# A change to a kernel

A Trainium2 kernel in raw Bass. Each change is traced through the code before it is run; then its result is given, and at the end why.

## The inputs

From the reference program:

~~~python
kernel_name = 'mk_conv_seq_d1_conv_nchw256_r2_2ba782'
_drawn_inputs = setup_inputs
def setup_inputs(seed: int=0):
    np.random.seed(seed)
    _w = jnp.asarray
    def _rec_inputs():
        import jax
        import jax.numpy as jnp
        _gk = jax.random.key(seed)
        x = -0.0002928 + 1 * jax.random.normal(jax.random.fold_in(_gk, 1), (4, 128, 32, 32), jnp.float32)
        return x
    x = _rec_inputs()
    def _L0_conv_setup():
        import jax, jax.numpy as jnp
        import numpy as np
        GN_GROUPS = 8
        GN_EPS = 1e-05
        def _group_norm(x, w, b):
            B, C, H, W = x.shape
            g = x.reshape(B, GN_GROUPS, C // GN_GROUPS, H * W)
            mean = g.mean(axis=(2, 3), keepdims=True)
            var = g.var(axis=(2, 3), keepdims=True)
            g = (g - mean) * jax.lax.rsqrt(var + GN_EPS)
            h = g.reshape(B, C, H * W)
            return h * w[None, :, None] + b[None, :, None]
        key = jax.random.key(seed)
        ks = jax.random.split(key, 11)
        B, C, H, W = (4, 128, 32, 32)
        s = 1.0 / np.sqrt(C)
        inp = {'x': jax.random.normal(ks[0], (B, C, H, W), dtype=jnp.float32), 'gn_w': jnp.ones((C,), jnp.float32), 'gn_b': jnp.zeros((C,), jnp.float32), 'qw': jax.random.normal(ks[1], (C, C), jnp.float32) * s, 'qb': jnp.zeros((C,), jnp.float32), 'kw': jax.random.normal(ks[2], (C, C), jnp.float32) * s, 'kb': jnp.zeros((C,), jnp.float32), 'vw': jax.random.normal(ks[3], (C, C), jnp.float32) * s, 'vb': jnp.zeros((C,), jnp.float32), 'pw': jax.random.normal(ks[4], (C, C), jnp.float32) * s, 'pb': jnp.zeros((C,), jnp.float32)}
        return inp
    _L0_conv_all = _L0_conv_setup()
    _L0_conv_in = {k: v for k, v in _L0_conv_all.items() if k in ('gn_w', 'gn_b', 'qw', 'qb', 'kw', 'kb', 'vw', 'vb', 'pw', 'pb')}
    del _L0_conv_all
    return {'x': x, 'L0_conv_gn_w': _L0_conv_in['gn_w'], 'L0_conv_gn_b': _L0_conv_in['gn_b'], 'L0_conv_qw': _L0_conv_in['qw'], 'L0_conv_qb': _L0_conv_in['qb'], 'L0_conv_kw': _L0_conv_in['kw'], 'L0_conv_kb': _L0_conv_in['kb'], 'L0_conv_vw': _L0_conv_in['vw'], 'L0_conv_vb': _L0_conv_in['vb'], 'L0_conv_pw': _L0_conv_in['pw'], 'L0_conv_pb': _L0_conv_in['pb']}
def setup_inputs(seed=0):
    import zlib
    import numpy as np
    out = dict(_drawn_inputs(seed))
    spreads = {'L0_conv_gn_w': (1.0, 0.2),
     'L0_conv_gn_b': (0.0, 0.1),
     'L0_conv_qb': (0.0, 0.734),
     'L0_conv_kb': (0.0, 0.8),
     'L0_conv_vb': (0.0, 0.1),
     'L0_conv_pb': (0.0, 0.1)}
    factors = {}
    for name, (base, spread) in spreads.items():
        noise = np.random.default_rng([zlib.crc32(name.encode()), seed]).standard_normal(out[name].shape)
        drawn = base * np.exp(spread * noise) if base else spread * noise
        out[name] = jnp.asarray(drawn.astype(out[name].dtype))
    for name, factor in factors.items():
        out[name] = (out[name] * factor).astype(out[name].dtype)
    return out
~~~

## The kernel

This version passes the check below. Parts that the changes do not touch are left out, as marked.

~~~python
from contextlib import ExitStack
import concourse.bass as bass
from concourse import mybir
from concourse.alu_op_type import AluOpType as ALU
F32 = mybir.dt.float32
F32R = mybir.dt.float32r
ACT = mybir.ActivationFunctionType
P = 128
Q = 32
NQ = P // Q
GROUPS = 8
EPS = 1e-5
BANK = 512
GC = 4
VSPLIT = (3, 3, 2)
SETS = (2, 2, 4, 4, 4, 4, 4, 4, 2, 2)
FIRST_UNIT_STEPS = (3, 5, 7, 9)
LAG = 7
def build(nc, x, vectors, weights, out):
    B, C, N = x.shape
    CH = N // P
    KT = N // P
    CQ = GC * Q
    HALVES = N // BANK
    PT = KT // 2
    VP = len(VSPLIT)
    VFIRST = [sum(VSPLIT[:k]) for k in range(VP)]
    SCALE = float(C) ** -0.5
    CPG = C // GROUPS
    STEPS = B * CH
    L = B - 1
    NS = len(SETS)
    LS = NS - 1
    FIRST = [sum(SETS[:k]) for k in range(NS)]
    DIRECT = FIRST[LS]
    SPREAD_BY_DMA = NS - 2
    UW = 2 * CQ
    PN = 2 * P
    PW1 = P + 1
    assert B == 4 and C == P and HALVES == 2 and CH == 8 and KT == CH and sum(VSPLIT) == KT
    with ExitStack() as ctx:
        def sb(name, shape, dt=F32):
            return ctx.enter_context(nc.sbuf_tensor(name, shape, dt))
        def psum(name, shape):
            return ctx.enter_context(nc.psum_tensor(name, shape, F32))
        def sem(name):
            return ctx.enter_context(nc.semaphore(name))
        def set_of(c):
            n = max(k for k in range(NS) if FIRST[k] <= c)
            return n, c - FIRST[n]
        def is_direct(c):
            return c < SETS[0] or c >= DIRECT
        def direct_number(c):
            return c if c < SETS[0] else c - DIRECT + SETS[0]
        def columns(n):
            b, i = FIRST[n] // CH, FIRST[n] % CH
            return b, slice(P * i, P * (i + SETS[n]))
        def divided_in(c):
            for n in range(1, NS):
                last = FIRST[n] - 1
                if c == (FIRST_UNIT_STEPS[last] + (2 if n == 1 else 1) if last < GC else last + LAG + 1):
                    return n - 1
            return None
        w_in = sb("w_in", [P, 4, P])
        QW, KW, PW, VW = range(4)
        cols = sb("cols", [P, 6])
        GNW, GNB, QB, KB, VB, PB = range(6)
        ident = sb("ident", [P, P])
# ... lines 69 to 96 left out
        rden = sb("rden", [P, 2, GC])
        rden_rows = sb("rden_rows", [GC, 2, P])
        rden_bc = sb("rden_bc", [P, 2, BANK])
        xb = sb("xb", [P, B, N])
# ... lines 101 to 104 left out
        row_store = nc.dram_tensor("row_store", [SPREAD_BY_DMA, BANK], F32, kind="Internal").ap()
        S = psum("S", [P, 2, N])
        ACC = psum("ACC", [P, 2, BANK])
        A0 = psum("A0", [P, BANK])
        A1 = psum("A1", [P, BANK])
        sums = [A0[:, 0:PN]] + [ACC[:, n % 2, 0:P * SETS[n]] for n in range(1, LS)] + [S[:, 1, 0:PN]]
        PROD_V, PROD_ROW, PROD_G, PROD_C, PROD_B = 0, P, P + 1, P + 2, P + 3
        product_a = S[:, 0, 0:P]
        x0_loaded = [sem(f"x0_loaded{f}") for f in range(HALVES)]
# ... lines 114 to 118 left out
        cvar_ready, gvar_psum, gvar_ready, rstd_ready = map(sem, ("cvar_ready", "gvar_psum", "gvar_ready", "rstd_ready"))
# ... lines 120 to 123 left out
        g_psum, g_hi_ready, g_lo_ready = map(sem, ("g_psum", "g_hi_ready", "g_lo_ready"))
        v_psum, v_ready, row_ready = map(sem, ("v_psum", "v_ready", "row_ready"))
        xb_ready = sem("xb_ready")
        scores_psum, rowmin_ready, probs_ready, blocks_ready = map(sem, ("scores_psum", "rowmin_ready", "probs_ready", "blocks_ready"))
        moved = [[sem(f"moved{k}_{a}") for a in range(NQ)] for k in range(2)]
        MOVED = 16 * NQ
        part_done = sem("part_done")
        rden_ready, rows_psum, rows_ready, rows_stored = map(sem, ("rden_ready", "rows_psum", "rows_ready", "rows_stored"))
        rows_spread = [sem(f"rows_spread{k}") for k in range(2)]
        bc_psum, bc_ready = map(sem, ("bc_psum", "bc_ready"))
        normed_ready, out_ready, tail_out_ready, stored = map(sem, ("normed_ready", "out_ready", "tail_out_ready", "stored"))
        tp_psum = sem("tp_psum")
        pair_ready = [sem(f"pair_ready{f}") for f in range(HALVES)]
        def moved_view(n):
            return pT[:, n % 2, 0:SETS[n] * N].rearrange("p (a t n) -> p a t n", a=NQ, t=KT)
        def blocks_view(n):
            return blocks[:, n % 2, 0:SETS[n] * N].rearrange("p (j t c q) -> p j t c q", j=NQ, t=KT, c=SETS[n])
        block = ctx.enter_context(nc.Block())
        @block.sync
        def _(sp):
            def move_set(n):
                sp.wait_ge(blocks_ready, FIRST[n + 1] - SETS[0])
                if n > 2:
                    sp.wait_ge(part_done, FIRST[n - 1])
                for a in range(NQ):
                    for j in range(NQ):
                        sp.dma_start(moved_view(n)[Q * j:Q * (j + 1), a].rearrange("p t n -> p (t n)"),
                                     blocks_view(n)[Q * a:Q * (a + 1), j].rearrange("p t c q -> p (t c q)"))\
                          .then_inc(moved[n % 2][a], 16)
            def spread_rows(n):
                sp.wait_ge(rows_ready, n + 1)
                sp.dma_start(row_store[n, 0:P * SETS[n]].rearrange("(c q) -> c q", q=P), rden_rows[0:SETS[n], n % 2, :])\
                  .then_inc(rows_stored, 16)
                sp.wait_ge(rows_stored, 16 * (n + 1))
                if n > 1:
                    sp.wait_ge(out_ready, n - 1)
                sp.dma_start(rden_bc[:, n % 2, 0:P * SETS[n]], row_store[n:n + 1, 0:P * SETS[n]].to_broadcast([P, P * SETS[n]]))\
                  .then_inc(rows_spread[n % 2], 16)
            def store_set(n):
                if n < SPREAD_BY_DMA:
                    sp.wait_ge(out_ready, n + 1)
                else:
                    sp.wait_ge(tail_out_ready, n - SPREAD_BY_DMA + 1)
                b, cs = columns(n)
                sp.dma_start(out[b, :, cs], xb[:, b, cs]).then_inc(stored, 16)
            for f in range(HALVES):
                cs = slice(BANK * f, BANK * (f + 1))
                sp.dma_start(x_sb[:, 0, cs], x[0, :, cs]).then_inc(x0_loaded[f], 16)
            sp.wait_ge(x0_loaded[0], 16)
            sp.dma_start(x_sb[:, 1, :], x[1]).then_inc(x1_loaded, 16)
            sp.dma_start(x_sb[:, 2:B, :], x[2:B].rearrange("b c n -> c b n")).then_inc(xs_loaded, 16)
            spread_rows(0)
            move_set(1)
            spread_rows(1)
            store_set(0)
            for n in range(2, LS - 1):
                move_set(n)
                if n > 2:
                    store_set(n - 2)
                spread_rows(n)
            move_set(LS - 1)
            for n in range(LS - 3, NS):
                store_set(n)
            sp.wait_ge(stored, 16 * NS)
        @block.tensor
        def _(pe):
            def group_deviations(b):
                pe.wait_ge(chan_ready, b + 1)
                if b > 0:
                    pe.wait_ge(gvar_ready, b)
                if b == 2:
                    pe.wait_ge(normed_ready, 1)
                pe.matmul(A0[:, 0:1], deviation[:, :], chan[:, 0:1], start=True, stop=True).then_inc(dmean_psum, 1)
            def group_vars(b):
                pe.wait_ge(cvar_ready, b + 1)
                pe.wait_ge(neg_mean_ready, b + 1)
                pe.matmul(A0[:, 2:3], group_mean[:, :], cvar[:, :], start=True, stop=True).then_inc(gvar_psum, 1)
            def query_key_product():
                pe.wait_ge(w_loaded, 16)
                pe.matmul(product_a, w_in[:, QW, :], w_in[:, KW, :], start=True, stop=True).then_inc(prod_psum, 1)
            def value_products():
# ... lines 205 to 212 left out
                pe.matmul(A1[:, PROD_B:PROD_B + 1], w_in[:, PW, :], cols[:, VB:VB + 1], start=True, stop=True)
                pe.matmul(A1[:, PROD_V:PROD_V + P], w_in[:, VW, :], w_in[:, PW, :], start=True, stop=True).then_inc(prod_psum, 1)
            def keep_warm(n):
                for _ in range(n):
                    pe.matmul(S[:, 0, BANK:BANK + P], ident[:, :], ident[:, :], start=True, stop=True)
            def project_g(b, f):
                to = ACC[:, 0, :] if b == 0 and f == 0 else A1[:, :]
                cs = slice(BANK * f, BANK * (f + 1))
                if b == 0 and f == 0:
                    pe.wait_ge(wa_hi_ready, 1)
                    pe.wait_ge(wa_lo_ready, 1)
                else:
                    pe.wait_ge(v_ready, VP * b if f == 0 else VP * b + 2)
                    pe.wait_ge(row_ready, VP * b if f == 0 else VP * b + 2)
                    if f == 0:
                        pe.wait_ge(rows_ready, 2 * b)
                pe.wait_ge(h_hi_ready, HALVES * b + f + 1)
                pe.matmul(to, wa_hi[:, :], h_hi[:, b % 2, cs], start=True, stop=False)
                pe.matmul(to, wa_lo[:, :], h_hi[:, b % 2, cs], start=False, stop=False)
                if b == 0:
                    pe.wait_ge(h0_lo_ready, f + 1)
                else:
                    pe.wait_ge(h_lo_ready, b)
                pe.matmul(to, wa_hi[:, :], h_lo[:, b % 2, cs], start=False, stop=True).then_inc(g_psum, 1)
            def value_tiles(b, k):
                if b == 0 and k == 0:
                    pe.wait_ge(wpv_ready, 2)
                    pe.wait_ge(bias_ready, 1)
                    pe.wait_ge(h0_ready[0], 1)
                elif k == 0 or k == 2:
                    if b > 0:
                        pe.wait_ge(h_ready, b)
                    pe.wait_ge(g_lo_ready, HALVES * b + 1 + k // 2)
                else:
                    if b == 0 and k == 1:
                        pe.wait_ge(h0_ready[1], 1)
                    pe.wait_ge(v_ready, VP * b + k)
                    pe.wait_ge(row_ready, VP * b + k)
                for u in range(VSPLIT[k]):
                    t = VFIRST[k] + u
                    last = pe.matmul(A1[:, PW1 * u:PW1 * (u + 1)], h[:, P * t:P * (t + 1)], wpv[:, 0:PW1], start=True, stop=True)
                last.then_inc(v_psum, 1)
            def scores(c):
# ... lines 256 to 262 left out
                elif i == 0 or c == 1 or i == GC:
                    half = 2 if i == GC else 1
                    pe.wait_ge(g_hi_ready, HALVES * b + half)
                    pe.wait_ge(g_lo_ready, HALVES * b + half)
                if c > 1:
                    pe.wait_ge(rowmin_ready, c - 1)
# ... lines 269 to 273 left out
                for f in range(HALVES):
                    ks = slice(BANK * f, BANK * (f + 1))
                    last = pe.matmul(S[:, c % 2, ks], g_lo[:, qs], h_hi[:, b % 2, ks], start=False, stop=True)
                last.then_inc(scores_psum, 1)
            def turn_rden(n):
                b = FIRST[n + 1] // CH if n > 1 else 0
                pe.wait_ge(rden_ready, n + 1)
                pe.wait_ge(v_ready, VP * (b + 1))
                pe.wait_ge(row_ready, VP * (b + 1))
                if n > 0:
                    pe.wait_ge(rows_ready, n)
                pe.transpose(A1[0:SETS[n], 0:P], rden[:, n % 2, 0:SETS[n]], ident[:, :]).then_inc(rows_psum, 1)
            def broadcast_rden(n):
                pe.wait_ge(rden_ready, n + 1)
                pe.wait_ge(rowmin_ready, STEPS - 1)
                for c in range(SETS[n]):
                    last = pe.transpose(S[:, 0, BANK * (n % 2) + P * c:BANK * (n % 2) + P * (c + 1)],
                                        rden[:, n % 2, c:c + 1].to_broadcast([P, P]), ident[:, :])
                last.then_inc(bc_psum, 1)
            def direct_unit(n, half):
                if half == 0:
                    for f in range(HALVES):
                        pe.wait_ge(pair_ready[f], 2 if n == 0 else 4)
                    pe.wait_ge(v_ready, VP if n == 0 else VP * B)
                    if n == 0:
                        pe.wait_ge(gvar_ready, 2)
                for t in range(PT * half, PT * (half + 1)):
                    last = pe.matmul(sums[n], v[:, FIRST[n] // CH % 3, t, :], pair_T[:, t].rearrange("p d q -> p (d q)"),
                                     start=(t == 0), stop=(t == KT - 1))
                last.then_inc(part_done, 1)
            def moved_unit(n, u):
                b, size = FIRST[n] // CH, SETS[n]
                a0, width, half = (2 * (u // 2), 2, u % 2) if size == GC else (0, NQ, u)
                if u == 0:
                    pe.wait_ge(v_ready, VP * (b + 1))
                    if n > 2:
                        pe.wait_ge(normed_ready, n - 1)
                    else:
                        for f in range(HALVES):
                            pe.wait_ge(pair_ready[f], 2)
                if half == 0:
                    for a in range(a0, a0 + width):
                        pe.wait_ge(moved[n % 2][a], MOVED * ((n + 1) // 2))
                to = sums[n].rearrange("p (a n) -> p a n", a=NQ)[:, a0:a0 + width]
                for t in range(PT * half, PT * (half + 1)):
                    last = pe.matmul(to, v[:, b % 3, t, :], moved_view(n)[:, a0:a0 + width, t, :], start=(t == 0), stop=(t == KT - 1))
                last.then_inc(part_done, 1)
            def value_unit(m):
                n, u = set_of(m)
                if n in (0, LS):
                    direct_unit(n, u)
                else:
                    moved_unit(n, u)
            def transpose_probs(c):
                k = direct_number(c)
                pe.wait_ge(probs_ready, c + 1)
                for f in range(HALVES):
                    to = (ACC[:, f, :] if c < SETS[0] else (A1, A0)[f])
                    if c == 0:
                        pe.wait_ge(g_lo_ready, HALVES)
                    if c == DIRECT:
                        pe.wait_ge(rows_ready, SPREAD_BY_DMA)
                        pe.wait_ge(gvar_ready, B)
                        pe.wait_ge(part_done, SETS[0])
                    if k > 0:
                        pe.wait_ge(pair_ready[f], k)
                    for w in range(PT):
                        t = PT * f + w
                        last = pe.transpose(to[:, P * w:P * (w + 1)], s_sb[:, c % 3, P * t:P * (t + 1)], ident[:, :])
                    last.then_inc(tp_psum, 1)
            pe.wait_ge(ident_ready, 2)
            keep_warm(9)
# ... lines 346 to 355 left out
            for c in range(STEPS):
# ... lines 357 to 365 left out
                        group_vars(b + 1)
                if i == 2:
                    value_tiles(b, 2)
                if i == 3 and (b == 0 or c > CH):
                    turn_rden(2 * b if b > 0 else 0)
                if i == 5:
                    turn_rden(2 * b + 1)
                if i == 6 and b < L:
                    project_g(b + 1, 0)
                if i == 7 and b < L:
                    value_tiles(b + 1, 0)
                if c > 0 and is_direct(c - 1):
                    transpose_probs(c - 1)
                if c in FIRST_UNIT_STEPS:
                    value_unit(FIRST_UNIT_STEPS.index(c))
                if c >= LAG + GC:
                    value_unit(c - LAG)
            value_unit(STEPS - LAG)
            transpose_probs(STEPS - 1)
            for m in range(STEPS - LAG + 1, FIRST[LS - 1]):
                value_unit(m)
            broadcast_rden(LS - 1)
            broadcast_rden(LS)
            for m in range(FIRST[LS - 1], STEPS):
                value_unit(m)
        @block.scalar
        def _(act):
            def normalize_hi(b, f0, f1):
                act.wait_ge(gshift_ready, b + 1)
                if b > 1:
                    act.wait_ge(scores_psum, CH * (b - 1))
                cs = slice(BANK * f0, BANK * f1)
                act.activation(h_hi[:, b % 2, cs], x_sb[:, b, cs], ACT.Identity, bias=gshift[:, :], scale=gscale[:, :])\
                   .then_inc(h_hi_ready, f1 - f0)
            def normalize(b):
                act.wait_ge(v_psum, VP * b)
                act.activation(h[:, :], x_sb[:, b, :], ACT.Identity, bias=gshift[:, :], scale=gscale[:, :]).then_inc(h_ready, 1)
            def round_g(b, f):
                act.wait_ge(g_psum, HALVES * b + f + 1)
                if b > 0:
                    act.wait_ge(scores_psum, CH * (b - 1) + GC * (f + 1))
                if b == 0 and f == 0:
                    act.wait_ge(g0_lo_first, 1)
                    act.activation(g_hi[:, P:BANK], ACC[:, 0, P:BANK], ACT.Identity, bias=g_bias).then_inc(g_hi_ready, 1)
                    return
                act.activation(g_hi[:, BANK * f:BANK * (f + 1)], A1[:, :], ACT.Identity, bias=g_bias).then_inc(g_hi_ready, 1)
            def round_first_g():
                act.wait_ge(g_psum, 1)
                act.wait_ge(wpv_ready, 1)
                act.activation(g_hi[:, 0:P], ACC[:, 0, 0:P], ACT.Identity, bias=g_bias).then_inc(g0_hi_first, 1)
            def copy_v(b, k):
                act.wait_ge(v_psum, VP * b + k + 1)
                if b > 2:
                    act.wait_ge(part_done, CH * (b - 2))
                n = VSPLIT[k]
                act.copy(v[:, b % 3, VFIRST[k]:VFIRST[k] + n, :],
                         A1[:, 0:PW1 * n].rearrange("p (t c) -> p t c", t=n)[:, :, 0:P]).then_inc(v_ready, 1)
            def exponentials(c):
                n, k = set_of(c)
                act.wait_ge(rowmin_ready, c + 1)
                if n > 1 and k == 0:
                    act.wait_ge(rden_ready, n - 1)
                act.activation(s_sb[:, c % 3, :], s_sb[:, c % 3, :], ACT.Exp, bias=rowmin[:, c % CH:c % CH + 1], scale=-1.0,
                               accum_out=den[:, n % 2, k:k + 1]).then_inc(probs_ready, 1)
            def copy_rows(n):
                act.wait_ge(rows_psum, n + 1)
                if n > 1:
                    act.wait_ge(rows_stored, 16 * (n - 1))
                act.copy(rden_rows[0:SETS[n], n % 2, :], A1[0:SETS[n], 0:P]).then_inc(rows_ready, 1)
            def copy_rden(n):
                act.wait_ge(bc_psum, n - SPREAD_BY_DMA + 1)
                act.wait_ge(out_ready, n - 1)
                act.copy(rden_bc[:, n % 2, 0:PN], S[:, 0, BANK * (n % 2):BANK * (n % 2) + PN]).then_inc(bc_ready, 1)
            def copy_pair(c):
                k = direct_number(c)
                act.wait_ge(tp_psum, HALVES * k + 1)
                if c == DIRECT:
                    act.wait_ge(part_done, SETS[0])
                frm = ACC[:, 0, :] if c < SETS[0] else A1[:, :]
                act.copy(pair_T[:, 0:PT, c % 2, :], frm.rearrange("p (t q) -> p t q", t=PT)).then_inc(pair_ready[0], 1)
            act.dma_start(cols[:, :], vectors).then_inc(cols_loaded, 16)
            act.dma_start(w_in[:, 0:2, :], weights[0:2].rearrange("n a b -> a n b")).then_inc(w_loaded, 16)
# ... lines 448 to 454 left out
            act.wait_ge(prod_psum, 2)
            act.mul(wpv[:, P:P + 3], A1[:, PROD_ROW:PROD_ROW + 3], -SCALE).then_inc(wpv_ready, 1)
            act.copy(wpv[:, 0:P], A1[:, PROD_V:PROD_V + P]).then_inc(wpv_ready, 1)
            act.activation(out_bias[:, :], A1[:, PROD_B:PROD_B + 1], ACT.Identity, bias=cols[:, PB:PB + 1]).then_inc(bias_ready, 1)
            round_first_g()
            round_g(0, 0)
            copy_v(0, 0)
            for c in range(STEPS):
# ... lines 463 to 470 left out
                    normalize_hi(b + 1, 0, HALVES)
                if i == 4 and b < L:
                    normalize(b + 1)
                if i == 4:
                    copy_rows(2 * b if b > 0 else 0)
                if i == 6:
                    copy_rows(2 * b + 1)
                if i == 6 and b < L:
                    round_g(b + 1, 0)
                if i == 7 and b < L:
                    copy_v(b + 1, 0)
                if c > 0 and is_direct(c - 1):
                    copy_pair(c - 1)
                exponentials(c)
            copy_pair(STEPS - 1)
# ... lines 486 to 488 left out
        def _(dve):
            def half_stats(b, f):
                if b == 0:
                    dve.wait_ge(x0_loaded[f], 16)
                else:
                    dve.wait_ge(x1_loaded if b == 1 else xs_loaded, 16)
                    dve.wait_ge(chan_ready, b)
                dve.bn_stats(bn[:, f, :], x_sb[:, b, BANK * f:BANK * (f + 1)]).then_inc(bn_ready, 1)
            def channel_stats(b):
                dve.wait_ge(bn_ready, HALVES * (b + 1))
                if b > 0:
                    dve.wait_ge(dmean_psum, b)
                    dve.wait_ge(cvar_ready, b)
                    dve.wait_ge(neg_mean_ready, b)
                dve.bn_aggr(chan[:, :], bn[:, :, :].rearrange("p a b -> p (a b)")).then_inc(chan_ready, 1)
            def channel_vars(b):
                dve.wait_ge(dmean_psum, b + 1)
                if b > 0:
                    dve.wait_ge(gvar_psum, b)
                    dve.wait_ge(gshift_ready, b)
                dve.scalar_tensor_tensor(cvar[:, :], A0[:, 0:1], A0[:, 0:1], chan[:, 1:2], ALU.mult, ALU.add).then_inc(cvar_ready, 1)
                dve.tensor_tensor(neg_mean[:, :], A0[:, 0:1], chan[:, 0:1], ALU.subtract).then_inc(neg_mean_ready, 1)
            def group_var(b):
                dve.wait_ge(gvar_psum, b + 1)
                if b > 0:
                    dve.wait_ge(rstd_ready, b)
                dve.tensor_scalar(gvar[:, :], A0[:, 2:3], EPS, None, ALU.add).then_inc(gvar_ready, 1)
# ... lines 516 to 526 left out
            def split_h0(f):
                dve.wait_ge(h0_ready[f], 1)
                dve.wait_ge(h_hi_ready, f + 1)
                cs = slice(BANK * f, BANK * (f + 1))
                dve.tensor_tensor(h_lo[:, 0, cs], h[:, cs], h_hi[:, 0, cs].bitcast(F32), ALU.subtract).then_inc(h0_lo_ready, 1)
            def split_g(b, f):
                dve.wait_ge(g_hi_ready, HALVES * b + f + 1)
                cs = slice(BANK * f, BANK * (f + 1))
                if b == 0 and f == 0:
                    dve.scalar_tensor_tensor(g_lo[:, P:BANK], ACC[:, 0, P:BANK], g_bias, g_hi[:, P:BANK].bitcast(F32), ALU.add, ALU.subtract)\
                       .then_inc(g_lo_ready, 1)
                    return
                dve.scalar_tensor_tensor(g_lo[:, cs], A1[:, :], g_bias, g_hi[:, cs].bitcast(F32), ALU.add, ALU.subtract)\
                   .then_inc(g_lo_ready, 1)
            def split_first_g():
                dve.wait_ge(g0_hi_first, 1)
                dve.scalar_tensor_tensor(g_lo[:, 0:P], ACC[:, 0, 0:P], g_bias, g_hi[:, 0:P].bitcast(F32), ALU.add, ALU.subtract)\
                   .then_inc(g0_lo_first, 1)
            def row_terms(b, k):
                n, t0 = VSPLIT[k], VFIRST[k]
                tiles = A1[:, 0:PW1 * n].rearrange("p (t c) -> p t c", t=n)
                dve.wait_ge(v_ready, VP * b + k + 1)
                if b > 1:
                    dve.wait_ge(rowmin_ready, CH * (b - 1))
                dve.tensor_scalar(row_term[:, b % 2, t0:t0 + n], tiles[:, :, P], row_const, None, ALU.add).then_inc(row_ready, 1)
            def drain_scores(c):
                b, i = c // CH, c % CH
                dve.wait_ge(scores_psum, c + 1)
                if i in VFIRST:
                    dve.wait_ge(row_ready, VP * b + VFIRST.index(i) + 1)
                if c > 2:
                    if is_direct(c - 3):
                        dve.wait_ge(tp_psum, HALVES * (direct_number(c - 3) + 1))
                    else:
                        dve.wait_ge(blocks_ready, c - 2 - SETS[0])
                dve.tensor_scalar(s_sb[:, c % 3, :], S[:, c % 2, :], row_term[:, b % 2, i:i + 1], None, ALU.add, ALU.min,
                                  accum_out=rowmin[:, i:i + 1]).then_inc(rowmin_ready, 1)
            def transpose_blocks(c):
                n, k = set_of(c)
                dve.wait_ge(probs_ready, c + 1)
                if n > 2 and k == 0:
                    for a in range(NQ):
                        dve.wait_ge(moved[n % 2][a], MOVED * ((n - 1) // 2))
                dve.transpose(blocks_view(n)[:, :, :, k, :].rearrange("p j t q -> p t j q"),
                              s_sb[:, c % 3, :].rearrange("p (t j q) -> p t j q", t=KT, j=NQ)).then_inc(blocks_ready, 1)
            def invert_denominators(n):
                dve.wait_ge(probs_ready, FIRST[n] + SETS[n])
                if n > 1:
                    dve.wait_ge(rows_psum, n - 1)
                dve.reciprocal(rden[:, n % 2, 0:SETS[n]], den[:, n % 2, 0:SETS[n]]).then_inc(rden_ready, 1)
            def divide(n):
                dve.wait_ge(part_done, FIRST[n] + SETS[n])
                if n < SPREAD_BY_DMA:
                    dve.wait_ge(rows_spread[n % 2], 16 * (n // 2 + 1))
                else:
                    dve.wait_ge(bc_ready, n - SPREAD_BY_DMA + 1)
                by_rden = rden_bc[:, n % 2, 0:P * SETS[n]]
                if n in (0, LS):
                    dve.tensor_tensor(by_rden, sums[n], by_rden, ALU.mult).then_inc(normed_ready, 1)
                else:
                    by_rden = by_rden.rearrange("p (c a q) -> p a c q", c=SETS[n], a=NQ)
                    dve.tensor_tensor(by_rden, sums[n].rearrange("p (a c q) -> p a c q", a=NQ, c=SETS[n]), by_rden, ALU.mult)\
                       .then_inc(normed_ready, 1)
            def add_residual(n):
                b, cs = columns(n)
                dve.wait_ge(normed_ready, n + 1)
                dve.wait_ge(xb_ready, b + 1)
                dve.tensor_tensor(xb[:, b, cs], rden_bc[:, n % 2, 0:P * SETS[n]], xb[:, b, cs], ALU.add).then_inc(tail_out_ready, 1)
            def copy_pair(c):
                k = direct_number(c)
                dve.wait_ge(tp_psum, HALVES * (k + 1))
                if c == DIRECT:
                    dve.wait_ge(part_done, SETS[0])
                frm = ACC[:, 1, :] if c < SETS[0] else A0[:, :]
                dve.tensor_copy(pair_T[:, PT:KT, c % 2, :], frm.rearrange("p (t q) -> p t q", t=PT)).then_inc(pair_ready[1], 1)
            dve.memset(minus_half[:, :], -0.5).then_inc(half_ready, 1)
            half_stats(0, 0)
# ... lines 604 to 624 left out
            for c in range(STEPS):
# ... lines 626 to 632 left out
                if divided_in(c) is not None:
                    divide(divided_in(c))
                drain_scores(c)
                if c > 0 and not is_direct(c - 1):
                    transpose_blocks(c - 1)
                if c in FIRST[1:]:
                    invert_denominators(FIRST.index(c) - 1)
# ... lines 640 to 650 left out
                    half_stats(b + 2, 0)
                    half_stats(b + 2, 1)
                    channel_stats(b + 2)
                if c > 0 and is_direct(c - 1):
                    copy_pair(c - 1)
            invert_denominators(LS)
            copy_pair(STEPS - 1)
            for n in range(SPREAD_BY_DMA - 1, NS):
                divide(n)
                if n >= SPREAD_BY_DMA:
                    add_residual(n)
        @block.gpsimd
        def _(pool):
            def group_scale(b):
                pool.wait_ge(gvar_ready, b + 1)
                if b == 1:
                    pool.wait_ge(h0_ready[0], 1)
                    pool.wait_ge(h_hi_ready, HALVES)
                if b > 1:
                    pool.wait_ge(h_ready, b - 1)
                    pool.wait_ge(h_hi_ready, HALVES * b)
                pool.tensor_tensor(rstd[:, :], gvar[:, :], minus_half[:, :], ALU.pow).then_inc(rstd_ready, 1)
                pool.wait_ge(rstd_ready, b + 1)
                pool.tensor_tensor(gscale[:, :], rstd[:, :], cols[:, GNW:GNW + 1], ALU.mult).then_inc(gscale_ready, 1)
            def split_h(b):
                pool.wait_ge(h_ready, b)
                pool.wait_ge(h_hi_ready, HALVES * (b + 1))
                if b > 1:
                    pool.wait_ge(scores_psum, CH * (b - 1))
                pool.tensor_tensor(h_lo[:, b % 2, :], h[:, :], h_hi[:, b % 2, :].bitcast(F32), ALU.subtract).then_inc(h_lo_ready, 1)
            def add_bias(b):
                if b == 0:
                    pool.wait_ge(bias_ready, 1)
                else:
                    pool.wait_ge(x1_loaded if b == 1 else xs_loaded, 16)
                pool.tensor_scalar(xb[:, b, :], x_sb[:, b, :], 1.0, out_bias[:, :], ALU.mult, ALU.add).then_inc(xb_ready, 1)
            def add_residual(n):
                b, cs = columns(n)
                pool.wait_ge(normed_ready, n + 1)
                pool.wait_ge(xb_ready, b + 1)
                pool.tensor_tensor(xb[:, b, cs], rden_bc[:, n % 2, 0:P * SETS[n]], xb[:, b, cs], ALU.add).then_inc(out_ready, 1)
            pool.memset(ident[:, :], 0.0).then_inc(ident_ready, 1)
            pool.wait_ge(ident_ready, 1)
            pool.affine_select(out=ident[:, :], in_=ident[:, :], compare_op=ALU.not_equal, fill=1.0, base=0,
# ... lines 695 to 704 left out
            pool.wait_ge(gm_ready, 3)
            pool.tensor_tensor(deviation[:, :], ident[:, :], group_mean[:, :], ALU.subtract).then_inc(dev_ready, 1)
            pool.wait_ge(half_ready, 1)
            pool.wait_ge(cols_loaded, 16)
# ... lines 709 to 723 left out
def kernel(x, L0_conv_gn_w, L0_conv_gn_b, L0_conv_qw, L0_conv_qb, L0_conv_kw, L0_conv_kb,
# ... lines 725 to 728 left out
    B, C, H, W = x.shape
# ... lines 730 to 736 left out
    ins = {n: nc.dram_tensor(n, a.shape, mybir.dt.from_np(a.dtype), kind="ExternalInput").ap()
           for n, a in arrays.items()}
    out = nc.dram_tensor("out", arrays["x"].shape, F32, kind="ExternalOutput").ap()
# ... lines 740 to 743 left out
~~~

## The check

Each version is built for the chip and then run in the instruction-level simulator with its race detector on. The run must end, and the outputs must be finite and agree with the reference within bounds. A version can fail by a data race, a semaphore race, a deadlock, NaN or inf, wrong values, a read of memory that it has not written, or a refusal by the build. The simulator fills memory that was never written with NaN and refuses most reads of bytes that still belong to an earlier tile. The race detector takes semaphore waits and drains, with what follows from them, as order. Queue order serves between TensorE's matmuls and transposes, except in the row-tile case below; on another engine it does not order a compute instruction's write after an earlier compute instruction's read, whatever the distance. It also counts as data races, when nothing orders them, two engines on one PSUM bank and 32-partition quadrant, reads included; two matmuls from different row tiles of one tiling mode into one bank and quadrant; and two Pool instructions in which different Q7 cores both read or both write the same 16 partitions, the cores being counted from each operand's start partition. A wait on an engine's compute instruction covers its earlier compute instructions. Most reads of SBUF or PSUM bytes last written under another tensor's name are refused, padding included.

## Change 1, to the kernel above

~~~diff
--- before.py
+++ after.py
@@ -13,9 +13,9 @@
 BANK = 512
 GC = 4
 VSPLIT = (3, 3, 2)
-SETS = (2, 2, 4, 4, 4, 4, 4, 4, 2, 2)
-FIRST_UNIT_STEPS = (3, 5, 7, 9)
-LAG = 7
+SETS = (2, 4, 4, 4, 4, 4, 4, 4, 2)
+FIRST_UNIT_STEPS = (4, 5)
+LAG = 8
 def build(nc, x, vectors, weights, out):
     B, C, N = x.shape
     CH = N // P
@@ -53,13 +53,16 @@
         def direct_number(c):
             return c if c < SETS[0] else c - DIRECT + SETS[0]
         def columns(n):
-            b, i = FIRST[n] // CH, FIRST[n] % CH
-            return b, slice(P * i, P * (i + SETS[n]))
+            return slice(P * FIRST[n], P * (FIRST[n] + SETS[n]))
+        def last_batch(n):
+            return (FIRST[n] + SETS[n] - 1) // CH
+        def crosses(n):
+            return FIRST[n] // CH != last_batch(n)
         def divided_in(c):
-            for n in range(1, NS):
-                last = FIRST[n] - 1
-                if c == (FIRST_UNIT_STEPS[last] + (2 if n == 1 else 1) if last < GC else last + LAG + 1):
-                    return n - 1
+            for n in range(LS - 2):
+                last = FIRST[n] + SETS[n] - 1
+                if c == (FIRST_UNIT_STEPS[last] + 3 if n == 0 else last + LAG + 1):
+                    return n
             return None
         w_in = sb("w_in", [P, 4, P])
         QW, KW, PW, VW = range(4)
@@ -107,7 +110,8 @@
         ACC = psum("ACC", [P, 2, BANK])
         A0 = psum("A0", [P, BANK])
         A1 = psum("A1", [P, BANK])
-        sums = [A0[:, 0:PN]] + [ACC[:, n % 2, 0:P * SETS[n]] for n in range(1, LS)] + [S[:, 1, 0:PN]]
+        sums = [ACC[:, n % 2, 0:P * SETS[n]] for n in range(LS)] + [S[:, 1, 0:PN]]
+        last_sums = [ACC[:, (LS - 1) % 2, 0:UW], ACC[:, LS % 2, 0:UW]]
         PROD_V, PROD_ROW, PROD_G, PROD_C, PROD_B = 0, P, P + 1, P + 2, P + 3
         product_a = S[:, 0, 0:P]
         x0_loaded = [sem(f"x0_loaded{f}") for f in range(HALVES)]
@@ -128,12 +132,14 @@
         moved = [[sem(f"moved{k}_{a}") for a in range(NQ)] for k in range(2)]
         MOVED = 16 * NQ
         part_done = sem("part_done")
-        rden_ready, rows_psum, rows_ready, rows_stored = map(sem, ("rden_ready", "rows_psum", "rows_ready", "rows_stored"))
+        rden_ready, rows_psum, rows_ready = map(sem, ("rden_ready", "rows_psum", "rows_ready"))
+        rows_stored = [sem(f"rows_stored{k}") for k in range(2)]
         rows_spread = [sem(f"rows_spread{k}") for k in range(2)]
         bc_psum, bc_ready = map(sem, ("bc_psum", "bc_ready"))
-        normed_ready, out_ready, tail_out_ready, stored = map(sem, ("normed_ready", "out_ready", "tail_out_ready", "stored"))
+        normed_ready, last_normed, out_ready, tail_out_ready, stored = map(sem, ("normed_ready", "last_normed", "out_ready", "tail_out_ready", "stored"))
         tp_psum = sem("tp_psum")
         pair_ready = [sem(f"pair_ready{f}") for f in range(HALVES)]
+        xb_flat = xb[:, :, :].rearrange("p b n -> p (b n)")
         def moved_view(n):
             return pT[:, n % 2, 0:SETS[n] * N].rearrange("p (a t n) -> p a t n", a=NQ, t=KT)
         def blocks_view(n):
@@ -151,10 +157,7 @@
                                      blocks_view(n)[Q * a:Q * (a + 1), j].rearrange("p t c q -> p (t c q)"))\
                           .then_inc(moved[n % 2][a], 16)
             def spread_rows(n):
-                sp.wait_ge(rows_ready, n + 1)
-                sp.dma_start(row_store[n, 0:P * SETS[n]].rearrange("(c q) -> c q", q=P), rden_rows[0:SETS[n], n % 2, :])\
-                  .then_inc(rows_stored, 16)
-                sp.wait_ge(rows_stored, 16 * (n + 1))
+                sp.wait_ge(rows_stored[n % 2], 16 * (n // 2 + 1))
                 if n > 1:
                     sp.wait_ge(out_ready, n - 1)
                 sp.dma_start(rden_bc[:, n % 2, 0:P * SETS[n]], row_store[n:n + 1, 0:P * SETS[n]].to_broadcast([P, P * SETS[n]]))\
@@ -163,9 +166,13 @@
                 if n < SPREAD_BY_DMA:
                     sp.wait_ge(out_ready, n + 1)
                 else:
-                    sp.wait_ge(tail_out_ready, n - SPREAD_BY_DMA + 1)
-                b, cs = columns(n)
-                sp.dma_start(out[b, :, cs], xb[:, b, cs]).then_inc(stored, 16)
+                    sp.wait_ge(tail_out_ready, 2 if n == LS else 3)
+                at = P * FIRST[n]
+                while at < P * (FIRST[n] + SETS[n]):
+                    b, first = at // N, at % N
+                    width = min(N, first + P * (FIRST[n] + SETS[n]) - at) - first
+                    sp.dma_start(out[b, :, first:first + width], xb[:, b, first:first + width]).then_inc(stored, 16)
+                    at += width
             for f in range(HALVES):
                 cs = slice(BANK * f, BANK * (f + 1))
                 sp.dma_start(x_sb[:, 0, cs], x[0, :, cs]).then_inc(x0_loaded[f], 16)
@@ -176,23 +183,24 @@
             move_set(1)
             spread_rows(1)
             store_set(0)
-            for n in range(2, LS - 1):
+            for n in range(2, LS):
                 move_set(n)
+                if n < SPREAD_BY_DMA:
+                    spread_rows(n)
                 if n > 2:
                     store_set(n - 2)
-                spread_rows(n)
-            move_set(LS - 1)
-            for n in range(LS - 3, NS):
-                store_set(n)
-            sp.wait_ge(stored, 16 * NS)
+            store_set(LS - 2)
+            store_set(LS)
+            store_set(LS - 1)
+            sp.wait_ge(stored, 16 * (NS + sum(crosses(n) for n in range(NS))))
         @block.tensor
         def _(pe):
             def group_deviations(b):
                 pe.wait_ge(chan_ready, b + 1)
                 if b > 0:
                     pe.wait_ge(gvar_ready, b)
-                if b == 2:
-                    pe.wait_ge(normed_ready, 1)
+                if b > 1:
+                    pe.wait_ge(rows_ready, 2 * (b - 1))
                 pe.matmul(A0[:, 0:1], deviation[:, :], chan[:, 0:1], start=True, stop=True).then_inc(dmean_psum, 1)
             def group_vars(b):
                 pe.wait_ge(cvar_ready, b + 1)
@@ -224,8 +232,6 @@
                 else:
                     pe.wait_ge(v_ready, VP * b if f == 0 else VP * b + 2)
                     pe.wait_ge(row_ready, VP * b if f == 0 else VP * b + 2)
-                    if f == 0:
-                        pe.wait_ge(rows_ready, 2 * b)
                 pe.wait_ge(h_hi_ready, HALVES * b + f + 1)
                 pe.matmul(to, wa_hi[:, :], h_hi[:, b % 2, cs], start=True, stop=False)
                 pe.matmul(to, wa_lo[:, :], h_hi[:, b % 2, cs], start=False, stop=False)
@@ -276,13 +282,11 @@
                     last = pe.matmul(S[:, c % 2, ks], g_lo[:, qs], h_hi[:, b % 2, ks], start=False, stop=True)
                 last.then_inc(scores_psum, 1)
             def turn_rden(n):
-                b = FIRST[n + 1] // CH if n > 1 else 0
                 pe.wait_ge(rden_ready, n + 1)
-                pe.wait_ge(v_ready, VP * (b + 1))
-                pe.wait_ge(row_ready, VP * (b + 1))
+                pe.wait_ge(gvar_ready, min(FIRST[n + 1] // CH + 2, B))
                 if n > 0:
                     pe.wait_ge(rows_ready, n)
-                pe.transpose(A1[0:SETS[n], 0:P], rden[:, n % 2, 0:SETS[n]], ident[:, :]).then_inc(rows_psum, 1)
+                pe.transpose(A0[0:SETS[n], 0:P], rden[:, n % 2, 0:SETS[n]], ident[:, :]).then_inc(rows_psum, 1)
             def broadcast_rden(n):
                 pe.wait_ge(rden_ready, n + 1)
                 pe.wait_ge(rowmin_ready, STEPS - 1)
@@ -295,28 +299,33 @@
                     for f in range(HALVES):
                         pe.wait_ge(pair_ready[f], 2 if n == 0 else 4)
                     pe.wait_ge(v_ready, VP if n == 0 else VP * B)
-                    if n == 0:
-                        pe.wait_ge(gvar_ready, 2)
                 for t in range(PT * half, PT * (half + 1)):
                     last = pe.matmul(sums[n], v[:, FIRST[n] // CH % 3, t, :], pair_T[:, t].rearrange("p d q -> p (d q)"),
                                      start=(t == 0), stop=(t == KT - 1))
                 last.then_inc(part_done, 1)
             def moved_unit(n, u):
-                b, size = FIRST[n] // CH, SETS[n]
-                a0, width, half = (2 * (u // 2), 2, u % 2) if size == GC else (0, NQ, u)
-                if u == 0:
+                b, part, half = (FIRST[n] + u) // CH, u // 2, u % 2
+                if half == 0:
                     pe.wait_ge(v_ready, VP * (b + 1))
-                    if n > 2:
+                    if u == 0 and n > 1:
                         pe.wait_ge(normed_ready, n - 1)
-                    else:
-                        for f in range(HALVES):
-                            pe.wait_ge(pair_ready[f], 2)
-                if half == 0:
-                    for a in range(a0, a0 + width):
+                    if u == 2 and n == LS - 1:
+                        pe.wait_ge(normed_ready, n)
+                    for a in range(NQ) if crosses(n) else (2 * part, 2 * part + 1):
                         pe.wait_ge(moved[n % 2][a], MOVED * ((n + 1) // 2))
-                to = sums[n].rearrange("p (a n) -> p a n", a=NQ)[:, a0:a0 + width]
+                probs = moved_view(n)
+                if crosses(n):
+                    cs = slice(2 * Q * part, 2 * Q * (part + 1))
+                    to = sums[n].rearrange("p (a n) -> p a n", a=NQ)[:, :, cs]
+                    probs = probs[:, :, :, cs]
+                elif n == LS - 1:
+                    to = last_sums[part].rearrange("p (a n) -> p a n", a=2)
+                    probs = probs[:, 2 * part:2 * (part + 1)]
+                else:
+                    to = sums[n][:, UW * part:UW * (part + 1)].rearrange("p (a n) -> p a n", a=2)
+                    probs = probs[:, 2 * part:2 * (part + 1)]
                 for t in range(PT * half, PT * (half + 1)):
-                    last = pe.matmul(to, v[:, b % 3, t, :], moved_view(n)[:, a0:a0 + width, t, :], start=(t == 0), stop=(t == KT - 1))
+                    last = pe.matmul(to, v[:, b % 3, t, :], probs[:, :, t, :], start=(t == 0), stop=(t == KT - 1))
                 last.then_inc(part_done, 1)
             def value_unit(m):
                 n, u = set_of(m)
@@ -329,12 +338,14 @@
                 pe.wait_ge(probs_ready, c + 1)
                 for f in range(HALVES):
                     to = (ACC[:, f, :] if c < SETS[0] else (A1, A0)[f])
-                    if c == 0:
-                        pe.wait_ge(g_lo_ready, HALVES)
-                    if c == DIRECT:
+                    if c == 0 and f == 0:
+                        pe.wait_ge(g_lo_ready, 1)
+                    if c == DIRECT and f == 0:
+                        pe.wait_ge(v_ready, VP * B)
+                        pe.wait_ge(row_ready, VP * B)
+                    if c == DIRECT and f == 1:
                         pe.wait_ge(rows_ready, SPREAD_BY_DMA)
                         pe.wait_ge(gvar_ready, B)
-                        pe.wait_ge(part_done, SETS[0])
                     if k > 0:
                         pe.wait_ge(pair_ready[f], k)
                     for w in range(PT):
@@ -366,19 +377,19 @@
                         group_vars(b + 1)
                 if i == 2:
                     value_tiles(b, 2)
-                if i == 3 and (b == 0 or c > CH):
-                    turn_rden(2 * b if b > 0 else 0)
-                if i == 5:
-                    turn_rden(2 * b + 1)
+                if c - 1 in FIRST[1:LS]:
+                    turn_rden(FIRST.index(c - 1) - 1)
                 if i == 6 and b < L:
                     project_g(b + 1, 0)
                 if i == 7 and b < L:
                     value_tiles(b + 1, 0)
-                if c > 0 and is_direct(c - 1):
+                if c - 2 in range(SETS[0]):
+                    transpose_probs(c - 2)
+                if c > DIRECT:
                     transpose_probs(c - 1)
                 if c in FIRST_UNIT_STEPS:
                     value_unit(FIRST_UNIT_STEPS.index(c))
-                if c >= LAG + GC:
+                if c >= LAG + SETS[0]:
                     value_unit(c - LAG)
             value_unit(STEPS - LAG)
             transpose_probs(STEPS - 1)
@@ -386,8 +397,12 @@
                 value_unit(m)
             broadcast_rden(LS - 1)
             broadcast_rden(LS)
-            for m in range(FIRST[LS - 1], STEPS):
-                value_unit(m)
+            value_unit(FIRST[LS - 1])
+            value_unit(FIRST[LS - 1] + 1)
+            value_unit(DIRECT)
+            value_unit(DIRECT + 1)
+            value_unit(FIRST[LS - 1] + 2)
+            value_unit(FIRST[LS - 1] + 3)
         @block.scalar
         def _(act):
             def normalize_hi(b, f0, f1):
@@ -430,12 +445,15 @@
             def copy_rows(n):
                 act.wait_ge(rows_psum, n + 1)
                 if n > 1:
-                    act.wait_ge(rows_stored, 16 * (n - 1))
-                act.copy(rden_rows[0:SETS[n], n % 2, :], A1[0:SETS[n], 0:P]).then_inc(rows_ready, 1)
+                    act.wait_ge(rows_stored[n % 2], 16 * (n // 2))
+                act.copy(rden_rows[0:SETS[n], n % 2, :], A0[0:SETS[n], 0:P]).then_inc(rows_ready, 1)
+                act.wait_ge(rows_ready, n + 1)
+                act.dma_start(row_store[n, 0:P * SETS[n]].rearrange("(c q) -> c q", q=P), rden_rows[0:SETS[n], n % 2, :])\
+                   .then_inc(rows_stored[n % 2], 16)
             def copy_rden(n):
                 act.wait_ge(bc_psum, n - SPREAD_BY_DMA + 1)
                 act.wait_ge(out_ready, n - 1)
-                act.copy(rden_bc[:, n % 2, 0:PN], S[:, 0, BANK * (n % 2):BANK * (n % 2) + PN]).then_inc(bc_ready, 1)
+                act.copy(rden_bc[:, n % 2, 0:P * SETS[n]], S[:, 0, BANK * (n % 2):BANK * (n % 2) + P * SETS[n]]).then_inc(bc_ready, 1)
             def copy_pair(c):
                 k = direct_number(c)
                 act.wait_ge(tp_psum, HALVES * k + 1)
@@ -471,15 +489,17 @@
                     normalize_hi(b + 1, 0, HALVES)
                 if i == 4 and b < L:
                     normalize(b + 1)
-                if i == 4:
-                    copy_rows(2 * b if b > 0 else 0)
-                if i == 6:
-                    copy_rows(2 * b + 1)
+                if i == 4 and c - 2 in FIRST[1:LS]:
+                    copy_rows(FIRST.index(c - 2) - 1)
                 if i == 6 and b < L:
                     round_g(b + 1, 0)
                 if i == 7 and b < L:
                     copy_v(b + 1, 0)
-                if c > 0 and is_direct(c - 1):
+                if i == 7 and c - 1 in FIRST[1:LS]:
+                    copy_rows(FIRST.index(c - 1) - 1)
+                if c - 2 in range(SETS[0]):
+                    copy_pair(c - 2)
+                if c > DIRECT:
                     copy_pair(c - 1)
                 exponentials(c)
             copy_pair(STEPS - 1)
@@ -575,7 +595,7 @@
                     dve.wait_ge(rows_psum, n - 1)
                 dve.reciprocal(rden[:, n % 2, 0:SETS[n]], den[:, n % 2, 0:SETS[n]]).then_inc(rden_ready, 1)
             def divide(n):
-                dve.wait_ge(part_done, FIRST[n] + SETS[n])
+                dve.wait_ge(part_done, FIRST[n] + SETS[n] if n < LS else STEPS - 2)
                 if n < SPREAD_BY_DMA:
                     dve.wait_ge(rows_spread[n % 2], 16 * (n // 2 + 1))
                 else:
@@ -588,10 +608,20 @@
                     dve.tensor_tensor(by_rden, sums[n].rearrange("p (a c q) -> p a c q", a=NQ, c=SETS[n]), by_rden, ALU.mult)\
                        .then_inc(normed_ready, 1)
             def add_residual(n):
-                b, cs = columns(n)
-                dve.wait_ge(normed_ready, n + 1)
-                dve.wait_ge(xb_ready, b + 1)
-                dve.tensor_tensor(xb[:, b, cs], rden_bc[:, n % 2, 0:P * SETS[n]], xb[:, b, cs], ALU.add).then_inc(tail_out_ready, 1)
+                dve.wait_ge(normed_ready, LS)
+                xs = xb_flat[:, columns(n)]
+                dve.tensor_tensor(xs, rden_bc[:, n % 2, 0:P * SETS[n]], xs, ALU.add).then_inc(tail_out_ready, 1)
+            def finish_last_moved(part):
+                n = LS - 1
+                dve.wait_ge(part_done, FIRST[n] + 2 if part == 0 else STEPS)
+                dve.wait_ge(bc_ready, 1)
+                by_rden = rden_bc[:, n % 2, 0:P * GC].rearrange("p (c a q) -> p a c q", c=GC, a=NQ)[:, 2 * part:2 * (part + 1)]
+                dve.tensor_tensor(by_rden, last_sums[part].rearrange("p (a c q) -> p a c q", a=2, c=GC), by_rden, ALU.mult)\
+                   .then_inc(last_normed, 1)
+                dve.wait_ge(last_normed, part + 1)
+                dve.wait_ge(xb_ready, B)
+                xs = xb_flat[:, columns(n)].rearrange("p (c a q) -> p a c q", c=GC, a=NQ)[:, 2 * part:2 * (part + 1)]
+                dve.tensor_tensor(xs, by_rden, xs, ALU.add).then_inc(tail_out_ready, 1)
             def copy_pair(c):
                 k = direct_number(c)
                 dve.wait_ge(tp_psum, HALVES * (k + 1))
@@ -633,6 +663,8 @@
                 if divided_in(c) is not None:
                     divide(divided_in(c))
                 drain_scores(c)
+                if c - 2 in range(SETS[0]):
+                    copy_pair(c - 2)
                 if c > 0 and not is_direct(c - 1):
                     transpose_blocks(c - 1)
                 if c in FIRST[1:]:
@@ -651,14 +683,15 @@
                     half_stats(b + 2, 0)
                     half_stats(b + 2, 1)
                     channel_stats(b + 2)
-                if c > 0 and is_direct(c - 1):
+                if c > DIRECT:
                     copy_pair(c - 1)
             invert_denominators(LS)
             copy_pair(STEPS - 1)
-            for n in range(SPREAD_BY_DMA - 1, NS):
-                divide(n)
-                if n >= SPREAD_BY_DMA:
-                    add_residual(n)
+            divide(LS - 2)
+            finish_last_moved(0)
+            divide(LS)
+            add_residual(LS)
+            finish_last_moved(1)
         @block.gpsimd
         def _(pool):
             def group_scale(b):
@@ -685,10 +718,10 @@
                     pool.wait_ge(x1_loaded if b == 1 else xs_loaded, 16)
                 pool.tensor_scalar(xb[:, b, :], x_sb[:, b, :], 1.0, out_bias[:, :], ALU.mult, ALU.add).then_inc(xb_ready, 1)
             def add_residual(n):
-                b, cs = columns(n)
                 pool.wait_ge(normed_ready, n + 1)
-                pool.wait_ge(xb_ready, b + 1)
-                pool.tensor_tensor(xb[:, b, cs], rden_bc[:, n % 2, 0:P * SETS[n]], xb[:, b, cs], ALU.add).then_inc(out_ready, 1)
+                pool.wait_ge(xb_ready, last_batch(n) + 1)
+                xs = xb_flat[:, columns(n)]
+                pool.tensor_tensor(xs, rden_bc[:, n % 2, 0:P * SETS[n]], xs, ALU.add).then_inc(out_ready, 1)
             pool.memset(ident[:, :], 0.0).then_inc(ident_ready, 1)
             pool.wait_ge(ident_ready, 1)
             pool.affine_select(out=ident[:, :], in_=ident[:, :], compare_op=ALU.not_equal, fill=1.0, base=0,
~~~

### Trace

1. Hunks in order.
   - Constants: nine sets, first units at steps 4 and 5, LAG 8.
   - Helpers: `columns` becomes flat; `last_batch` and `crosses` are new; `divided_in` is rewritten.
   - PSUM map: `sums` uses ACC by parity, with S[:,1] for set 8; `last_sums` is new.
   - Semaphores: `rows_stored` is split in two; `last_normed` and the view `xb_flat` are new.
   - SP: the row store leaves `spread_rows`, `store_set` splits at batches, and the order and final count change.
   - PE: `group_deviations` gets a rows wait, `project_g` loses one, and `turn_rden` moves to A0.
   - PE units: `direct_unit`, `moved_unit`, `transpose_probs`, the step schedule and the tail order change.
   - ACT: `copy_rows` reads A0 and issues the store; `copy_rden` width, `copy_rows` steps and `copy_pair` steps change.
   - DVE: `divide` wait, `add_residual`, `finish_last_moved`, `copy_pair` steps and tail.
   - Pool: `add_residual` uses `last_batch` and the flat view.

2. Numbers. FIRST = 0,2,6,10,14,18,22,26,30; LS = 8; DIRECT = 30; SPREAD_BY_DMA = 7. Sets 2, 4 and 6 cross a batch. `divided_in` gives n=0 at 5+3=8, then 14, 18, 22, 26, 30 for n=1..5; set 6 is divided in the tail. Units 0 and 1 run at 4 and 5, unit 2 at c=10, unit 23 at c=31, then 24, 25, 26, 27, 30, 31, 28, 29. Each unit appears once.

3. ACC bank 0 at the start: is it free when `transpose_probs(0)` writes at c=2? `project_g(0,0)` put g there, and `g_lo_ready >= 1` comes from `split_g(0,0)`, which follows `split_first_g` and the g_hi reads. Bank 1 has no earlier printed reader. Unit 0 writes bank 0 after `pair_ready[f] >= 2`, so both copies have read. Set 1 takes bank 1 behind the same PE wait.

4. ACC reuse. Set 2 (bank 0) waits `normed_ready >= 1`, which is divide(0). Set 6 waits 5 (divide 4), set 7 waits 6 (divide 5, bank 1). Part 1 of set 7 goes to bank 0 and waits `normed_ready >= 7`, which is divide(6). Each wait names the last reader of its bank.

5. Crossing units. Set 2: u=0,1 have b=0, u=2,3 have b=1. `moved_view` orders n as c then q, so columns 0:64 are steps 6 and 7, and 64:128 are 8 and 9. Output and moving operand are both [P,4,64], 256 columns. Part 1's start clears the bank's bits while part 0 is complete; by the Trainium skill's PSUM page only bits are cleared, not data, so part 0 survives. `copy_v(3,·)` waits `part_done >= 8`, and units 0..7 are exactly the batch 0 readers.

6. A0 sharing. `turn_rden` runs at c=3,7,11,15,19,23,27 and waits for gvar_ready 2,2,3,3,4,4,4. Thus DVE has read the mean and variance columns. `group_deviations(2)` waits `rows_ready >= 2` and (3) waits 4, after the copies of turns 1 and 3. Can these waits close a cycle? They do if `group_deviations(2)` were issued before turn 1 at c=7; its call line is left out. The printed `group_vars(b + 1)` stands before `if i == 2`, which fits steps 8 to 11 for group 2. The exact DVE step of `group_var(1)` is also left out. The old `direct_unit` needed gvar_ready 2 at c=3, but the new wait stands ahead of `transpose_probs(1)`, which `drain_scores(4)` needs; DVE must produce it by its step 3. Printed lines show no contradiction.

7. A1 and the direct tail. At c=31 f=0 waits v_ready and row_ready 12, the last two A1 readers. f=1 waits `rows_ready >= 7` and gvar_ready 4 for A0. The dropped `part_done` wait stood on PE, which does not write pair_T; pair_T is protected by the `part_done` waits that both `copy_pair` functions keep. With the rows out of A1, `project_g` needs no rows wait.

8. Row path. copy_rows(0..6) fall at ACT steps 4,7,12,15,20,23,28, each no earlier than its turn. ACT waits `rows_ready >= n+1` before its DMA. Can two DMAs mix on one semaphore? copy_rows(2) waits rows_stored[0] >= 16 and n=4 waits 32, so the earlier one has landed. SP waits 16*(n//2+1), then spreads; out_ready n-1 frees the rden_bc slot.

9. Moves. Set 7 needs moved[1] at 64*4=256 from sets 1,3,5,7; set 6 needs 192. Move n waits `part_done >= FIRST[n-1]`, for n=3 six units, so set 1 is consumed. A crossing unit waits all four a; others wait their pair.

10. SP liveness. store 0 waits out_ready 1 (divide at DVE 8); then move 2 needs blocks 8 (DVE 10), ahead of unit 6 at PE 14. Spread 2 needs ACT 12. Move 3 needs blocks 12 (DVE 14) and part_done 6 (PE 13). Middle: move 5 needs blocks 20 (DVE 22) and part_done 14 (PE 21), ahead of unit 18 at PE 26; DVE step 27 waits move 5. Last: move 7 needs blocks 28 (DVE 30) and part_done 22 (PE 29). No printed wait points forward.

11. Tail. part_done is 28 after unit 27, 30 after 31, 32 after 29, matching 28, STEPS-2 and STEPS. broadcast_rden(7) fills S[:,0,512:1024] and (8) fills S[:,0,0:256], after rowmin_ready 31 covers score 30. Set 8 sums use S[:,1] after pair_ready 4, behind drain 31. copy_rden takes 512 and 256 columns, waiting out_ready 6 and 7. `finish_last_moved` multiplies [P,2,4,32] by `last_sums[part]` of 256 columns, one PSUM input, then waits last_normed.

12. `add_residual(LS)` lost xb_ready, but `finish_last_moved(0)` earlier on DVE waited `xb_ready >= B`. normed_ready is 8 after divide(8), equal to LS. tail_out_ready runs 1 (part 0), 2 (set 8), 3 (part 1); the stores wait 2 and 3. Set 2 stores 256+256 columns. DMAs total 9+3=12, matching the final wait.

13. rden WAR: invert(7) at DVE 30 waits rows_psum 6, set 5's transpose; invert(8) waits 7. The Pool call sequence is left out. It must issue `add_residual` 0..6 with `add_bias(1)` before set 2; that cannot be settled from printed lines.

14. Weighing: no printed line shows a fault. The riskiest access is set 7's second half writing ACC bank 0, closed by `pe.wait_ge(normed_ready, n)` with n=7. Remaining risk lies in the unseen Pool order and the A0 group schedule, which would show as a hang. The forecast is a pass.

Verdict before the run: it passes the check (chance of passing: 77 in 100).

### Result

The version passed the check. It also gave the right result on a Trainium2 chip.

## Why change 1 passed

A near version deadlocked:

~~~text
DeadlockException: Deadlock detected!
simulate(): machine quiescent with 6 timeline(s) still parked — deadlock:
  Core 0: PE is stuck at I-832 (EventSemaphore, just before kernel.py:353): rows_ready (Sem156) is 6 and must be >= 7. Everything found on this core that adds to it has run; ACT I-1065 (TensorCopy, kernel.py:449) is the last in program order.
  Core 0: SP is stuck at I-189 (EventSemaphore, just before kernel.py:163): rows_stored0 (Sem157) is 48 and must be >= 64. Everything found on this core that adds to it has run; ACT I-1049 (DMACopy, kernel.py:451) is the last in program order.
[cut]
~~~

From that version to this one:

~~~diff
--- before.py
+++ after.py
@@ -378,5 +378,5 @@
                 if i == 2:
                     value_tiles(b, 2)
-                if c - 1 in FIRST[1:LS - 1]:
+                if c - 1 in FIRST[1:LS]:
                     turn_rden(FIRST.index(c - 1) - 1)
                 if i == 6 and b < L:
@@ -490,5 +490,5 @@
                 if i == 4 and b < L:
                     normalize(b + 1)
-                if i == 4 and c - 2 in FIRST[1:LS - 1]:
+                if i == 4 and c - 2 in FIRST[1:LS]:
                     copy_rows(FIRST.index(c - 2) - 1)
                 if i == 6 and b < L:
@@ -496,5 +496,5 @@
                 if i == 7 and b < L:
                     copy_v(b + 1, 0)
-                if i == 7 and c - 1 in FIRST[1:LS - 1]:
+                if i == 7 and c - 1 in FIRST[1:LS]:
                     copy_rows(FIRST.index(c - 1) - 1)
                 if c - 2 in range(SETS[0]):
~~~

The easiest thing to break is the count of denominator rows. `SPREAD_BY_DMA = NS - 2` is now 7, so sets 0 to 6 must each be turned and copied. `if c - 1 in FIRST[1:LS]` does this: FIRST[1] to FIRST[7] are 2, 6, 10, 14, 18, 22, 26, so turns fall at steps 3, 7, 11, 15, 19, 23, 27. The two ACT conditions place `copy_rows` 0 to 6 at 4, 7, 12, 15, 20, 23, 28.

The near version's `FIRST[1:LS - 1]` drops 26. `turn_rden(6)` at step 27 and `copy_rows(6)` at step 28 are never issued. `rows_ready` then ends at 6, while PE's `pe.wait_ge(rows_ready, SPREAD_BY_DMA)` in `transpose_probs(30)` needs 7. `rows_stored0` ends at 48, from sets 0, 2 and 4, while `spread_rows(6)` needs 16 * (6 // 2 + 1) = 64. Both values are in the message. The third changed condition has the same effect either way, because step 27 has i = 3, not 7.

The rule comes from the code and the message: a wait for a count that no remaining instruction can supply parks its queue for ever. Restoring only the turn or only the copy is not run; the code then still leaves `rows_ready` at 6.

The trace in hindsight. The forecast was right. Steps 6 and 8 decided it: they list seven turns and seven copies, and step 7 sets them against `rows_ready >= 7`. Step 8's `16*(n//2+1)` gives 64 for set 6, the value that the near version never reached. Step 14 named ACC bank 0 as the riskiest access; its guard holds, but the near version broke at the row count. 

Step 6 rested on the left-out `group_deviations` call and `group_var` steps, step 13 on the left-out Pool sequence. The pass settles both doubts for the simulator; the chip's right result was also reported.

To carry over. When a change regroups work into sets, list every set index that each producer's step condition really reaches, and compare the total with the largest count each consumer waits for, the last set above all.
